# A change to a kernel

A Trainium2 kernel in raw Bass. Each change is traced through the code before it is run; then its result is given, and at the end why.

## The inputs

The reference program's inputs, by name, type and shape:

~~~text
x: float32 [3125, 256]
src: int32 [50000]
dst: int32 [50000]
L0_gnn_W1: float32 [3, 256, 256]
L0_gnn_b1: float32 [3, 256]
L0_gnn_W2: float32 [3, 256, 256]
L0_gnn_b2: float32 [3, 256]
L0_gnn_eps: float32 [3]
L0_gnn_gamma: float32 [3, 256]
L0_gnn_beta: float32 [3, 256]
L0_mix_w_qkv: float32 [256, 768]
L0_mix_b_qkv: float32 [768]
L0_mix_norm_g: float32 [256]
L0_mix_norm_b: float32 [256]
L0_mix_w_fc1: float32 [256, 768]
L0_mix_b_fc1: float32 [768]
L0_mix_w_fc2: float32 [768, 256]
L0_mix_b_fc2: float32 [256]
L0_ffn_router_w: float32 [8, 256]
L0_ffn_w1: float32 [8, 256, 256]
L0_ffn_b1: float32 [8, 256]
L0_ffn_w2: float32 [8, 256, 256]
L0_ffn_b2: float32 [8, 256]
~~~

## The kernel

This version passes the check below. Parts that the changes do not touch are left out, as marked.

~~~python
import math
import concourse.bass as bass
from concourse import mybir
from contextlib import ExitStack
def pipelined(eng, steps, count, unroll=2, head=2):
    lag = max(l for l, _ in steps)
    start = -(-(lag + head) // unroll) * unroll
    end = count // unroll * unroll
    def peeled(i):
        for l, fn in steps:
            if 0 <= i - l < count:
                fn(i - l, (i - l) % unroll, (i - l) // unroll)
# ... lines 13 to 23 left out
TOKEN_GROUPS = [14, 11]
def units_of(tiles):
# ... lines 26 to 32 stand in the diff
    fp16 = mybir.dt.float16
    fp8 = mybir.dt.float8e4
# ... lines 35 to 37 left out
    N, D = x.shape
    E = src.shape[0]
    L = gW1.shape[0]
    X = router_w.shape[0]
    F = w_fc1.shape[1]
    P = 125
    NT = N // P
    KD = D // 128
    KF = F // 128
    HD = 64
    ET = E // P
    CH = 4 * P
    NC = -(-N // CH)
    EPS = 1e-5
    KW = 17
    WIN = 128 * KW
# ... lines 54 to 57 left out
    assert NT * P == N and ET * P == E and NT == 4 * (NG - 1) + 1 and L == 3
    GROUPS = [(sum(TOKEN_GROUPS[:g]), n) for g, n in enumerate(TOKEN_GROUPS)]
    UNITS = [units_of(n) for n in TOKEN_GROUPS]
    group_of = [g for g, n in enumerate(TOKEN_GROUPS) for _ in range(n)]
    unit_base = [sum(UNITS[:g]) for g in range(len(GROUPS))]
# ... lines 63 to 69 stand in the diff
        def sb(name, shape, dt=fp32):
            return ctx.enter_context(nc.sbuf_tensor(name, shape, dt))
        def sem(name):
            return ctx.enter_context(nc.semaphore(name))
        def sems(name, n=2):
            return [ctx.enter_context(nc.semaphore(f"{name}{i}")) for i in range(n)]
        TABLE = -(-NT * NT * P // 4)
        HS = NT * D
        ident = sb("ident", [128, 128])
        zT = sb("zT", [128, KD, N])
        HsA = sb("HsA", [P, NT, 2, D], fp16)
# ... lines 81 to 88 stand in the diff
            def take(parts, *shape, dt=fp32):
                n = 1
                for d in shape:
                    n *= d
                words = n if dt in (fp32, i32) else (n + 1) // 2
                v = area[0:parts, where[0]:where[0] + words]
                where[0] += words
                assert where[0] <= end, (where, end)
                if dt != fp32:
                    v = v.bitcast(dt)[:, 0:n]
                if len(shape) == 2:
                    v = v.rearrange("p (a b) -> p a b", a=shape[0])
                if len(shape) == 3:
                    v = v.rearrange("p (a b c) -> p a b c", a=shape[0], b=shape[1])
                return v
            return take
        take = carve(small)
        eps8 = take(128, L)
        half = take(128, 1)
        st = take(P, 4, 6)
        mv = take(P, NT, 2)
# ... lines 110 to 118 stand in the diff
        rkcol = take(128, 1)
        badcol = take(128, 1)
        bad_f = take(1, 2)
# ... lines 122 to 137 stand in the diff
        tTt = take(128, 3, KD, P)
        W1 = take(128, KD, D)
        W2 = take(128, KD, D)
        b2bc = take(P, D)
        gabc = take(P, D)
# ... lines 143 to 151 stand in the diff
        rank8 = take(P, X)
# ... lines 153 to 160 stand in the diff
        below_q = zT[0:1, 1, 4 * TM:4 * TM + QM * X].rearrange("p (q x) -> p q x", x=X)
        free = 4 * TM + QM * X
# ... lines 163 to 168 stand in the diff
        gT = take(128, 2, KF, P)
        wqkv = take(128, KD, 3 * D)
# ... lines 171 to 194 left out
        base = take(P, 2, D)
# ... lines 196 to 215 left out
        take = carve(tokens, 0, 20 * D)
# ... lines 217 to 231 left out
        take = carve(arena, TABLE + 19 * D)
        OH = take(128, 2, (KW + 1) * NI, dt=fp16)
# ... lines 234 to 248 stand in the diff
        onehot = take(P, 2, N)
        s_lg, s_a, s_b, s_o1, s_o2 = take(P, X), take(P, X), take(P, X), take(P, X), take(P, X)
        s_col = take(P, 9)
        take = carve(rows_area)
        iota_n = take(P, N)
        rows = take(P, 2, D)
        src_sb = take(P, ET, dt=i32)
        dst_sb = take(P, ET, dt=i32)
# ... lines 257 to 259 left out
        bank = [ctx.enter_context(nc.psum_tensor(f"bank{i}", [128, 512], fp32)) for i in range(8)]
        s_const, s_clear, s_wld, s_eps = sem("s_const"), sem("s_clear"), sem("s_wld"), sem("s_eps")
        v_own, a_own, p_own = sem("v_own"), sem("a_own"), sem("p_own")
        x_ld, xn_st = sems("x_ld", 4), sem("xn_st")
        s_mv, s_rs, s_xn = sem("s_mv"), sem("s_rs"), sem("s_xn")
        s_xT, s_zT, s_G, s_hi, s_lo = sem("s_xT"), sem("s_zT"), sem("s_G"), sem("s_hi"), sem("s_lo")
        f_pe, f_dve, f_act = sem("f_pe"), sem("f_dve"), sem("f_act")
        w_ld, w_pool, w_dve, w_pe, w_win = sem("w_ld"), sem("w_pool"), sem("w_dve"), sem("w_pe"), sem("w_win")
        m_st, m_xf, m_xb, m_pre = sem("m_st"), sem("m_xf"), sem("m_xb"), sem("m_pre")
        m_mv, m_rs, m_hm, m_res, m_hT, m_hTs = sem("m_mv"), sem("m_rs"), sem("m_hm"), sem("m_res"), sem("m_hT"), sem("m_hTs")
        m_f1, m_g, m_f2, m_out = sem("m_f1"), sem("m_g"), sem("m_f2"), sem("m_out")
        b_oh, b_s4, b_ov, b_rank, b_x, b_rk, b_rkd, b_or = (sem("b_oh"), sem("b_s4"), sem("b_ov"), sem("b_rank"), sem("b_x"),
                                                            sem("b_rk"), sem("b_rkd"), sem("b_or"))
        b_v, b_vs, b_g, b_tab, b_ev, b_max = sem("b_v"), sem("b_vs"), sem("b_g"), sem("b_tab"), sem("b_ev"), sem("b_max")
        d_first, a_first, d_mm, a_add = sem("d_first"), sem("a_first"), sem("d_mm"), sem("a_add")
        l_w, l_m1, l_re, l_m2, l_pre, l_hb = sem("l_w"), sem("l_m1"), sem("l_re"), sem("l_m2"), sem("l_pre"), sem("l_hb")
        l_mv, l_rs, l_be, l_h, l_hi, l_lo = sem("l_mv"), sem("l_rs"), sem("l_be"), sem("l_h"), sem("l_hi"), sem("l_lo")
        l_hT, l_zT, l_xh = sem("l_hT"), sem("l_zT"), sem("l_xh")
# ... lines 278 to 289 stand in the diff
        q_go, q_mlp, q_moe = sem("q_go"), sem("q_mlp"), sem("q_moe")
        q_w, q_z, q_tab, q_iota, q_idx, q_oh, q_mm, q_add = (sem("q_w"), sem("q_z"), sem("q_tab"), sem("q_iota"), sem("q_idx"),
                                                             sem("q_oh"), sem("q_mm"), sem("q_add"))
        q_row = sems("q_row")
        past = {e.engine: sem(f"past_{n}") for n, e in (('sp', nc.sync), ('pe', nc.tensor), ('dve', nc.vector),
# ... lines 295 to 297 left out
        DENSE = 8 * NC - 8
        AT = [0, NT + 6, NT + 6 + DENSE]
        FIRST = [[t + 9 for t in range(NT)]] + [[AT[l] + (8 + t if t < 8 else min(4 + 8 * (t // 4) + t % 4, DENSE))
                                                 for t in range(NT)] for l in (1, 2)]
        UNIT_AT = AT[2] + DENSE + 2
        UNITS_A_TURN = 1
        TURNS = FIRST[2][NT - 1] + 7
        def due(l, turn):
            return [t for t in range(NT) if FIRST[l][t] == turn]
        def units_due(turn):
            if turn < UNIT_AT:
                return []
            first = (turn - UNIT_AT) * UNITS_A_TURN
            return list(range(first, first + UNITS_A_TURN)) if turn < TURNS - 1 else list(range(first, NUNIT + 4))
# ... lines 312 to 322 left out
        def tile_cols(t, n=1):
            return slice(t * P, (t + n) * P)
# ... lines 325 to 336 left out
        def unit_rows(areas, q):
            at = q - unit_base[unit_group[q]]
            return areas[unit_group[q]][at * 128:(at + 1) * 128, :]
        def group_end(t):
            g = group_of[t]
            return g if t == GROUPS[g][0] + GROUPS[g][1] - 1 else None
        def own(eng, s):
            count, at = [0], {}
            def mark(i, k=None):
                count[0] += 1
                at[k] = count[0]
                i.then_inc(s, 1)
                if k is None:
                    eng.wait_ge(s, count[0])
            def after(k):
                eng.wait_ge(s, at[k])
            return mark, after
        T_WIN = 2
# ... lines 355 to 361 stand in the diff
        @block.sync
        def _(sp):
            sp.dma_start(eps8[:, 0:L], geps.rearrange("(a l) -> a l", a=1).broadcast_to([128, L])).then_inc(s_eps, 16)
            def load_x(first, count, nth):
                rows = x[first * P:(first + count) * P, :].rearrange("(t p) d -> p t d", p=P)
                for r in (slice(0, WIDE), slice(WIDE, P)):
                    sp.dma_start(x_all[r, first:first + count, :], rows[r, :, :]).then_inc(x_ld[nth], 16)
# ... lines 369 to 384 left out
            sp.dma_start(bf2[:, :], b_fc2.rearrange("(a n) -> a n", a=1).broadcast_to([P, D])).then_inc(s_wld, 16)
            sp.wait_ge(w_pool, 1)
            sp.dma_start(dst_next[0:P - 1, :], dst[ET:E].rearrange("(p t) -> p t", t=ET)[:, 0:1]).then_inc(w_ld, 16)
            def layer_weights(l):
# ... lines 389 to 397 left out
                sp.dma_start(b2bc[:, :], gb2[l:l + 1, :].broadcast_to([P, D])).then_inc(l_w, 16)
# ... lines 399 to 403 left out
                sp.dma_start(gabc[:, :], ggamma[l:l + 1, :].broadcast_to([P, D])).then_inc(l_w, 16)
                sp.dma_start(bebc[:, :], gbeta[l:l + 1, :].broadcast_to([P, D])).then_inc(l_w, 16)
            for c in range(5):
                sp.wait_ge(s_xn, 5 * c + 5)
                sp.dma_start(h_dram[5 * c * P:5 * (c + 1) * P, :].rearrange("(t p) d -> p t d", p=P),
                             hrow[:, 5 * c:5 * c + 5, 0:D]).then_inc(xn_st, 16)
            layer_weights(0)
            sp.wait_ge(w_dve, 2)
            for j in range(NT):
                at = sp.value_load(start_i[0:1, j:j + 1], min_val=0, max_val=E - WIN)
                sp.dma_start(wsrc[:, j * KW:(j + 1) * KW], src[bass.ds(at, WIN)].rearrange("(p k) -> p k", p=128)).then_inc(w_win, 16)
                sp.dma_start(wdst[:, j * KW:(j + 1) * KW], dst[bass.ds(at, WIN)].rearrange("(p k) -> p k", p=128)).then_inc(w_win, 16)
            def mix_rows(area, first, n):
                return area[first * P:(first + n) * P, :].rearrange("(t p) d -> p t d", p=P)
# ... lines 418 to 427 stand in the diff
            sp.wait_ge(b_max, 1)
            sp.wait_ge(b_vs, NT)
            sp.wait_ge(m_st, 16 * 5)
            for c in range(5):
                sp.dma_start(x_all[:, 5 * c:5 * c + 5, :], mix_rows(acc_dram, 5 * c, 5)).then_inc(t_mix, 16)
            layer_weights(1)
            layer_weights(2)
            def load_expert(e, s):
                at = X - 1 - e
                sp.dma_start(wall[:, at, 0:2 * D].rearrange("p (k d) -> p k d", k=KD),
                             e_w1[e, :, :].rearrange("(k p) d -> p k d", p=128)).then_inc(s, 16)
                sp.dma_start(wall[:, at, 2 * D:4 * D].rearrange("p (k d) -> p k d", k=KD),
                             e_w2[e, :, :].rearrange("(k p) d -> p k d", p=128)).then_inc(s, 16)
                for k in range(KD):
                    sp.dma_start(wall[:, at, 4 * D + k:4 * D + k + 1],
                                 e_b1[e, k * 128:(k + 1) * 128].rearrange("(p a) -> p a", a=1)).then_inc(s, 16)
            sp.wait_ge(d_mm, KD * NC)
            for e in range(X - LATE):
                load_expert(e, e_w)
            sp.wait_ge(d_mm, 2 * KD * NC)
            for e in range(X - LATE, X):
                load_expert(e, e_late)
            for e in range(X):
                sp.dma_start(b2all[:, X - 1 - e, :], e_b2_rows[e:e + 1, :].broadcast_to([128, D])).then_inc(e_b2, 16)
            def load_unit(q):
                g = unit_group[q]
                if q == unit_base[g]:
# ... lines 455 to 472 stand in the diff
            with sp.If(slow):
                sp.sem_inc(q_go, 1)
# ... lines 475 to 477 left out
                for l in range(L):
                    if l:
                        sp.wait_ge(q_mlp, l * NT * SM * 16 + 16)
                    with sp.Fori(0, NT) as t:
                        sp.wait_ge(q_z, (l * NT + t) * 48 + 16)
                        alone(sp)
                        sp.dma_start(hin[:, :], h_dram[rows_of(t), :]).then_inc(q_z, 16)
# ... lines 485 to 513 left out
        def _(pe):
# ... lines 515 to 640 left out
            def first_sums(t, g):
                end = t == NT - 1
                w, at = (1, t) if end else (2, t - t % 2)
# ... lines 644 to 737 left out
            def token_ranks(g):
                first, n = GROUPS[g]
# ... lines 740 to 892 left out
        def _(dve):
            v = nc.vector
            mark, after = own(dve, v_own)
# ... lines 896 to 1103 left out
            def first_add(t):
                end = t == NT - 1
                w, at = (1, t) if end else (2, t - t % 2)
# ... lines 1107 to 1162 left out
            def token_constants():
                dve.wait_ge(g_bad, 1)
                for e in range(X):
                    v.memset(rank8[:, e:e + 1], float(X - e))
# ... lines 1167 to 1170 left out
                dve.wait_ge(r_const, 1)
            def x2(t):
# ... lines 1173 to 1188 stand in the diff
                lg = logits[:, first:first + n, :]
                r8 = by_row(rank8, n)
# ... lines 1191 to 1200 left out
                step(v.tensor_tensor(a, a, r8, ALU.mult))
                step(v.reduce_max(top[3], a, AX.X))
# ... lines 1203 to 1208 stand in the diff
                a, b, o1, o2 = [r[:, 0:n, :] for r in rt]
                total = bank[4][0:P, n * X:n * X + X]
                tiles, cum, begin = te[:, 1, :], te[:, 2, :], te[:, 3, :]
                step(v.tensor_scalar(te[:, 0, :], total, 63.5, 1.0 / 128, ALU.add, ALU.mult))
                step(v.tensor_scalar(te[:, 0, :], te[:, 0, :], MAGIC, None, ALU.add))
                step(v.tensor_scalar(tiles, te[:, 0, :], MAGIC, None, ALU.subtract))
                step(v.tensor_tensor(pre8[:, :, :], tri8[:, :, :], by_row(tiles, X), ALU.mult))
                step(v.reduce_sum(cum, pre8[:, :, :], AX.X))
                step(v.tensor_tensor(begin, cum, tiles, ALU.subtract))
# ... lines 1218 to 1223 left out
                v.tensor_copy(pos[:, :, first:first + n], posf[:, :, first:first + n]).then_inc(r_pos, 1)
# ... lines 1225 to 1231 left out
                v.tensor_copy(units[0:1, g, 0:Q], q_e).then_inc(u_map, 1)
            slot = {}
            def unit_w(q):
                g = unit_group[q]
                if q == unit_base[g]:
                    dve.wait_ge(u_map, g + 1)
                if q == 0:
                    dve.wait_ge(e_w, 16 * 4 * (X - LATE))
                    dve.wait_ge(d_mm, 2 * KD * NC)
                if q == 1:
                    dve.wait_ge(e_late, 16 * 4 * LATE)
                if q >= 3:
# ... lines 1244 to 1259 stand in the diff
                r = slice(first, first + n)
                dve.wait_ge(r_p, g + 1)
                step(v.tensor_scalar(wrec[:, r], expd[:, r], 1.0, None, ALU.add))
                step(v.reciprocal(wts[:, 0, r], wrec[:, r]))
                step(v.tensor_tensor(wts[:, 1, r], expd[:, r], wts[:, 0, r], ALU.mult))
            def combine(t):
                if t == GROUPS[group_of[t]][0]:
# ... lines 1267 to 1278 stand in the diff
            for turn in range(TURNS):
                j, t0 = turn, turn - 3
# ... lines 1281 to 1335 left out
                if 0 <= turn - AT[1] - 1 < 20:
                    for k in range(2 * (turn - AT[1] - 1) + 1, 2 * (turn - AT[1] - 1) + 3):
                        if k * WORDS < TABLE:
# ... lines 1339 to 1343 left out
                for t in due(2, turn - 5):
                    if group_end(t) is not None:
                        choose(group_end(t))
# ... lines 1347 to 1352 stand in the diff
                    if 0 <= q - 2 < NUNIT:
                        unit_y(q - 2)
                        combine_beside(q - 2)
            for t in range(GROUPS[1][0], NT):
                combine(t)
            slow = dve.value_load(bad[0:1, 0:1], min_val=0, max_val=1)
            with dve.If(slow):
                dve.sem_inc(q_go, 1)
                dve.wait_ge(q_go, 5)
                for l in range(L):
                    with dve.Fori(0, NT) as t:
                        dve.wait_ge(q_z, ((l * NT + t) * 3 + 2) * 16 + 16)
                        alone(dve)
                        v.tensor_copy(zT[:, :, rows_of(t)], bank[0][:, 0:KD * P].rearrange("p (k n) -> p k n", k=KD)).then_inc(q_z, 16)
# ... lines 1367 to 1371 left out
                    for f in range(KD):
                        def one(t, s, turn):
                            if not (isinstance(t, int) and t < 2):
                                dve.wait_ge(q_mm, (l * KD + f) * ET + t - 1)
                            v.tensor_scalar(onehot[:, s, :], iota_n, dst_f[:, bass.ds(t, 1)], 0.125, ALU.is_equal, ALU.mult).then_inc(q_oh, 1)
# ... lines 1377 to 1427 left out
        def _(act):
            a = nc.scalar
            mark, after = own(act, a_own)
# ... lines 1431 to 1441 left out
            for b in range(KD):
                for hh in range(2):
                    r = slice(hh * HD, (hh + 1) * HD)
                    i = a.activation(attn[r, b, r], bank[7][r, b * 128 + hh * HD:b * 128 + (hh + 1) * HD], ACT.Exp,
                                     bias=amax[r, b:b + 1], scale=float(HD) ** -0.5, accum_out=asum[r, b:b + 1])
# ... lines 1447 to 1452 left out
            def mix_gelu(t):
# ... lines 1454 to 1456 left out
                for m in range(KF):
                    i = a.activation(gT[:, t % 2, m, :], bank[4 + 2 * (t % 2) + m // 4][:, tile_cols(m % 4)], ACT.Gelu,
                                     bias=b1p[:, m:m + 1])
# ... lines 1460 to 1480 left out
            def evict(j, g):
# ... lines 1482 to 1484 left out
                a.activation(table[:, j, 4 * g:4 * g + w, :].rearrange("p i d -> p (i d)"),
                             bank[2 + n % 2][0:P, 0:w * P], ACT.Copy, scale=0.125, saturate=False).then_inc(b_ev, 1)
            def relu1(l, t):
# ... lines 1488 to 1492 left out
                for m in range(KD):
                    i = a.activation(tTs[:, n % 2, m, :], bank[6][:, tile_cols(m)], ACT.Relu, bias=b1c[:, m:m + 1], scale=8.0)
                i.then_inc(l_re, 1)
            def normed(t):
                act.wait_ge(l_rs, t + 1)
                a.activation(pre[:, t % 2, :], pre[:, t % 2, :], ACT.Identity, bias=nb[:, t % 2:t % 2 + 1],
                             scale=rs[:, t:t + 1]).then_inc(l_xh, 1)
# ... lines 1500 to 1505 stand in the diff
            def z_next(l, t):
                n = l * NT + t
                act.wait_ge(l_hT, n + 1)
                a.activation(zT[:, :, tile_cols(t)], bank[7 if l == 0 else 5][:, 0:KD * P].rearrange("p (k n) -> p k n", k=KD), ACT.Copy).then_inc(l_zT, 1)
# ... lines 1510 to 1514 left out
            def tok_lgs(t):
                act.wait_ge(t_lg, t + 1)
# ... lines 1517 to 1522 stand in the diff
                    act.wait_ge(u_m1, q - 1)
                a.activation(xT[:, q % 2, :, :].rearrange("p k n -> p (k n)"), bank[0][:, 0:KD * 128], ACT.Copy).then_inc(u_xT, 1)
            def unit_g(q):
# ... lines 1526 to 1528 left out
                for m in range(KD):
                    i = a.activation(gTe[:, q % 2, m, :], bank[1 + q % 2][:, m * 128:(m + 1) * 128], ACT.Gelu,
                                     bias=wcur[:, q % 3, 4 * D + m:4 * D + m + 1])
                i.then_inc(u_g, 1)
            for turn in range(TURNS):
# ... lines 1534 to 1559 left out
                for q in units_due(turn):
                    if q < NUNIT:
# ... lines 1562 to 1567 stand in the diff
                act.sem_inc(q_go, 1)
                act.wait_ge(q_go, 5)
                for l in range(L):
                    act.wait_ge(q_w, WL * (l + 1))
                    with act.Fori(0, NT) as t:
                        act.wait_ge(q_mlp, ((l * NT + t) * SM + 2) * 16 + 16)
                        for m in range(KD):
                            i = a.activation(tTs[:, 0, m, :], bank[0][:, tile_cols(m)], ACT.Relu, bias=b1c[:, m:m + 1], scale=8.0)
# ... lines 1576 to 1578 left out
                with act.Fori(0, NT) as t:
                    act.wait_ge(q_moe, (t * SX + 10) * 16 + 16)
                    a.activation(tTs[:, 0, :, :].rearrange("p k n -> p (k n)"), bank[0][:, 0:KD * P], ACT.Copy).then_inc(q_moe, 16)
                    for e in range(X):
                        act.wait_ge(q_moe, (t * SX + 32 + 5 * e) * 16 + 16)
                        for m in range(KD):
                            i = a.activation(tTs[:, 1, m, :], bank[0][:, tile_cols(m)], ACT.Gelu,
                                             bias=wall[:, X - 1 - e, 4 * D + m:4 * D + m + 1])
                        i.then_inc(q_moe, 16)
        @block.gpsimd
        def _(pool):
            g = nc.gpsimd
            mark, after = own(pool, p_own)
# ... lines 1592 to 1595 left out
            g.affine_select(out=ident[:, :], in_=ident[:, :], compare_op=ALU.not_equal, fill=1.0, base=0,
                            pattern=[[-1, 128]], channel_multiplier=1).then_inc(s_const, 1)
            pool.wait_ge(s_const, 5)
            def rsqrt(r, e, m):
                mark(g.tensor_scalar(e, m, EPS, None, ALU.add))
                return g.tensor_tensor(r, e, half[0:P, :], ALU.pow)
# ... lines 1602 to 1607 stand in the diff
            for t in range(NT):
                norm_rs(t)
# ... lines 1610 to 1620 left out
            def mix_rs(t):
                pool.wait_ge(m_mv, t + 1)
                rsqrt(rs[:, t:t + 1], ve[:, t:t + 1], mv[:, t, 1:2]).then_inc(m_rs, 1)
            def mix_res(t):
                pool.wait_ge(m_pre, t + 1)
                after(("r1", t))
                g.tensor_tensor(x_all[:, t, :], x_all[:, t, :], mpre[:, t % 2, :], ALU.add).then_inc(m_res, 1)
# ... lines 1628 to 1644 left out
            g.affine_select(out=tri[:, :], in_=tri[:, :], compare_op=ALU.is_gt, fill=0.0, base=0,
                            pattern=[[1, 128]], channel_multiplier=-1).then_inc(w_pool, 1)
            pool.wait_ge(w_pool, 3)
            step = mark
            def hb(l, t):
# ... lines 1650 to 1653 left out
                g.tensor_tensor(hrow[:, t, 0:D], hrow[:, t, 0:D], b2bc[:, :], ALU.add).then_inc(l_hb, 1)
            def ln_rs(l, t):
                n = l * NT + t
                pool.wait_ge(l_mv, n + 1)
                rsqrt(rs[:, t:t + 1], ve[:, t:t + 1], mv[:, t, 1:2]).then_inc(l_rs, 1)
# ... lines 1659 to 1666 left out
            def h_low(l, t):
                n = l * NT + t
                pool.wait_ge(l_hi, n + 1)
                Hs = hs_of(l + 1)
                g.tensor_tensor(Hs[:, t, 1, :], hrow[:, t, 0:D], Hs[:, t, 0, :], ALU.subtract).then_inc(l_lo, 1)
# ... lines 1672 to 1680 stand in the diff
                pool.wait_ge(s_clear, 3)
                g.affine_select(out=trie[:, :], in_=trie[:, :], compare_op=ALU.is_gt, fill=0.0, base=0,
                                pattern=[[1, 128]], channel_multiplier=-1).then_inc(r_pool, 1)
                pool.wait_ge(r_pool, 1)
            def second_weight(n):
                first, tiles = GROUPS[n]
                pool.wait_ge(r_d, n + 1)
                g.tensor_tensor(expd[:, first:first + tiles], euler[:, 0:tiles], lead[:, first:first + tiles], ALU.pow).then_inc(r_p, 1)
            def scatter(t, k):
                n = group_of[t]
                if t == 0 and k == 0:
                    pool.wait_ge(u_fill, 16 * NFILL)
                if t == GROUPS[n][0] and k == 0:
# ... lines 1694 to 1718 stand in the diff
                for t in due(0, turn - 1):
                    ln_first(t)
# ... lines 1721 to 1736 left out
                    token_constants()
                if turn == first_end + 6:
# ... lines 1739 to 1752 stand in the diff
                pool.sem_inc(q_go, 1)
                pool.wait_ge(q_go, 5)
                pool.dma_start(src_sb[:, :], src.rearrange("(p t) -> p t", p=P)).then_inc(q_tab, 16)
                pool.dma_start(dst_sb[:, :], dst.rearrange("(p t) -> p t", p=P)).then_inc(q_tab, 16)
                g.iota(iota_n, pattern=[[1, N]], base=0, channel_multiplier=0,
                       allow_small_or_imprecise_dtypes=True).then_inc(q_iota, 1)
                pool.wait_ge(q_tab, 32)
                for l in range(L):
                    pool.wait_ge(q_z, (l + 1) * NT * 48 + 16)
                    for f in range(KD):
                        def edge_rows(t, s, turn):
# ... lines 1764 to 1766 left out
                            g.tensor_copy(idx[:, s:s + 1], src_sb[:, bass.ds(t, 1)]).then_inc(q_idx, 1)
                            pool.wait_ge(q_idx, (l * KD + f) * ET + t + 1)
                            alone(pool)
                            g.indirect_dma_start(out=rows[:, s, :], out_offset=None, in_=h_dram,
                                                 in_offset=bass.IndirectOffsetOnAxis(ap=idx[:, s:s + 1], axis=0)).then_inc(q_row[s], 16)
# ... lines 1772 to 1790 left out
def kernel(**inputs):
# ... lines 1792 to 1796 left out
    arrays, args = {}, []
    for name in _INS:
        a = _np.ascontiguousarray(inputs[name])
        arrays[f"in_{name}"] = a
        args.append(nc.dram_tensor(f"in_{name}", a.shape, _mybir.dt.from_np(a.dtype), kind="ExternalInput").ap())
    shape = tuple(inputs['x'].shape)
    fp32 = _mybir.dt.float32
# ... lines 1804 to 1812 stand in the diff
~~~

## The check

Each version is built for the chip and then run in the instruction-level simulator with its race detector on. The run must end, and the outputs must be finite and agree with the reference within bounds. A version can fail by a data race, a semaphore race, a deadlock, NaN or inf, wrong values, a read of memory that it has not written, or a refusal by the build. The simulator fills memory that was never written with NaN and refuses most reads of bytes that still belong to an earlier tile. The race detector takes semaphore waits and drains, with what follows from them, as order. Queue order serves between TensorE's matmuls and transposes, except in the row-tile case below; on another engine it does not order a compute instruction's write after an earlier compute instruction's read, whatever the distance. It also counts as data races, when nothing orders them, two engines on one PSUM bank and 32-partition quadrant, reads included; two matmuls from different row tiles of one tiling mode into one bank and quadrant; and two Pool instructions in which different Q7 cores both read or both write the same 16 partitions, the cores being counted from each operand's start partition. A wait on an engine's compute instruction covers its earlier compute instructions. Most reads of SBUF or PSUM bytes last written under another tensor's name are refused, padding included.

## Change 1, to the kernel above

~~~diff
--- before.py
+++ after.py
@@ -26,7 +26,7 @@
     return (2 * tiles * P_TOK + N_EXP * 127) // 128
 def graph_block_kernel(nc, x, src, dst, gW1, gb1, gW2, gb2, geps, ggamma, gbeta,
                        w_qkv, b_qkv, norm_g, norm_b, w_fc1, b_fc1, w_fc2, b_fc2,
-                       router_w, e_w1, e_b1, e_w2, e_b2_rows, out, h_dram, acc_dram, xs_drams, ys_drams):
+                       router_w, e_w1, e_b1, e_w2, e_b2_rows, out, h_dram, acc_dram, xs_drams, y_dram):
     fp32 = mybir.dt.float32
     i32 = mybir.dt.int32
     u8 = mybir.dt.uint8
@@ -63,7 +63,7 @@
     unit_group = [g for g, n in enumerate(UNITS) for _ in range(n)]
     NUNIT = sum(UNITS)
     UW = 4 * D + KD
-    XS = 6
+    XS, YS = 6, 12
     ctx = ExitStack()
     with ctx:
         ctx.enter_context(nc.allow_non_contiguous_dma(reason="biases as columns, a few hundred elements"))
@@ -81,8 +81,8 @@
         arena = sb("arena", [128, TABLE + HS])
         rows_area = sb("rows_area", [128, NT * (D + 1)])
         tokens = sb("tokens", [128, NT * D])
-        work = sb("work", [128, 4348])
-        small = sb("small", [128, 330])
+        work = sb("work", [128, 4104])
+        small = sb("small", [128, 325])
         def carve(area, at=0, end=None):
             where = [at]
             end = area.shape[1] if end is None else end
@@ -110,9 +110,9 @@
         ve = take(P, NT)
         rs = take(P, NT)
         st2 = take(P, 2, 6)
-        mv2 = take(P, 2, 2)
+        mv2 = take(P, NT, 2)
         ve2 = take(P, 2)
-        rs2 = take(P, 2)
+        rs2 = take(P, NT)
         nb = take(P, 2)
         b1c = take(128, KD)
         sorted_ok = take(1, 1)
@@ -122,16 +122,13 @@
         bad = take(1, 1, dt=i32)
         rwT = take(128, KD, X)
         euler = take(P, max(TOKEN_GROUPS))
-        lead = take(P, NT)
-        expd = take(P, NT)
-        wrec = take(P, NT)
         hrow = rows_area[0:P, :].rearrange("p (t d) -> p t d", t=NT)
         table8 = arena[0:P, 0:TABLE].bitcast(fp8)
         table = table8[:, 0:NT * NT * P].rearrange("p (j i d) -> p j i d", j=NT, i=NT)
         table_words = arena[0:P, 0:TABLE].bitcast(i32)
         HsB = arena[0:P, TABLE:TABLE + HS].bitcast(fp16).rearrange("p (t a d) -> p t a d", t=NT, a=2)
+        tok = hrow
         x_all = tokens[0:P, :].rearrange("p (t d) -> p t d", t=NT)
-        tok = x_all
         take = carve(work)
         pre = take(P, 2, D)
         tTs = take(128, 2, KD, P)
@@ -143,9 +140,6 @@
         bebc = take(P, D)
         folded = carve(work, 3554)(P, 489, dt=i32)
         logits = take(P, NT, X)
-        wts = take(P, 2, NT)
-        posf = take(P, 2, NT)
-        pos = take(P, 2, NT, dt=i32)
         picks = take(P, NT * X, dt=fp16)
         trie = take(128, 128, dt=fp16)
         ones_e = take(128, 128, dt=fp16)
@@ -153,8 +147,6 @@
         tri8 = take(P, X, X)
         QM = max(UNITS)
         iota_q = take(1, QM)
-        unit_e = take(1, QM)
-        units = take(1, len(GROUPS), QM, dt=i32)
         TM = max(TOKEN_GROUPS)
         rt = [zT[0:P, 0, k * TM * X:(k + 1) * TM * X].rearrange("p (t x) -> p t x", x=X) for k in range(4)]
         tops = zT[0:P, 1, 0:4 * TM].rearrange("p (a t) -> p a t", a=4)
@@ -163,6 +155,17 @@
         pre8 = zT[0:P, 1, free:free + X * X].rearrange("p (a x) -> p a x", a=X)
         te = zT[0:P, 1, free + X * X:free + X * X + 4 * X].rearrange("p (a x) -> p a x", a=4)
         assert 4 * TM * X <= 4 * P and free + X * X + 4 * X <= 4 * P
+        take = carve(zT[:, 0, 4 * P:8 * P])
+        lead = take(P, NT)
+        expd = take(P, NT)
+        wrec = take(P, NT)
+        wts = take(P, 2, NT)
+        posf = take(P, 2, NT)
+        pos = take(P, 2, NT, dt=i32)
+        unit_e = take(1, QM)
+        units = take(1, len(GROUPS), QM, dt=i32)
+        c0 = take(P, NT)
+        c1 = take(P, NT)
         take = carve(arena)
         ones_row = take(1, 128)
         hmT = take(128, 2, KD, P)
@@ -234,15 +237,18 @@
         S2 = take(128, (KW + 2) * NI, dt=fp16)
         S4 = take(128, 2, KW * NI, dt=fp16)
         OHR = take(128, KW, NI, dt=fp16)
+        zeros = arena[:, TABLE:TABLE + D]
+        spare = arena[:, TABLE + D:TABLE + D + NUNIT]
         WALL = TABLE + HS - X * UW
         wall = arena[:, WALL:].rearrange("p (x w) -> p x w", x=X)
         LATE = -(-(TABLE - WALL) // UW)
         take = carve(arena, 0, WALL)
-        xs = take(128, XS, D)
+        xs = take(128, XS, D + 1)
         xT = take(128, 2, KD, 128)
         gTe = take(128, 2, KD, 128)
         wcur = take(128, 3, UW)
-        ys = take(128, XS, D)
+        ys = take(128, YS, D)
+        to = take(128, YS, dt=i32)
         yg = take(P, 4, 2, D)
         b2all = take(128, X, D)
         take = carve(tokens)
@@ -278,12 +284,14 @@
         g_col, g_row, g_bad = sem("g_col"), sem("g_row"), sem("g_bad")
         t_mix, t_mv, t_rs, t_t, t_T = sem("t_mix"), sem("t_mv"), sem("t_rs"), sem("t_t"), sem("t_T")
         t_Ts, t_lg, t_lgs, t_acc = sem("t_Ts"), sem("t_lg"), sem("t_lgs"), sem("t_acc")
+        t_c = sem("t_c")
         r_const, r_pool, r_M, r_d, r_p, r_rk, r_pos = (sem("r_const"), sem("r_pool"), sem("r_M"), sem("r_d"), sem("r_p"),
                                                       sem("r_rk"), sem("r_pos"))
         u_fill, u_map, u_sc = sem("u_fill"), sem("u_map"), sems("u_sc")
+        u_zero, u_to = sem("u_zero"), sem("u_to")
         e_w, e_late, e_rw = sem("e_w"), sem("e_late"), sem("e_rw")
         e_b2 = sem("e_b2")
-        u_ld, u_st = sems("u_ld", XS), sems("u_st", XS)
+        u_ld, u_st = sems("u_ld", XS), sems("u_st", YS)
         u_T, u_xT, u_w, u_m1, u_g, u_m2, u_y = (sem("u_T"), sem("u_xT"), sem("u_w"), sem("u_m1"), sem("u_g"), sem("u_m2"),
                                                 sem("u_y"))
         y_ld, y_acc, x_out = sems("y_ld", 4), sem("y_acc"), sem("x_out")
@@ -355,7 +363,7 @@
         NW = 9
         WL = 6 * 16
         WIDE = 120
-        NFILL = sum(-(-a.shape[0] // N) for a in xs_drams)
+        NFILL = 2 * len(GROUPS)
         LWN = L * NT
         SM, SX = 14, 32 + 5 * X
         block = ctx.enter_context(nc.Block())
@@ -418,10 +426,11 @@
             for c in range(5):
                 sp.wait_ge(m_out, 5 * c + 5)
                 sp.dma_start(mix_rows(acc_dram, 5 * c, 5), x_all[:, 5 * c:5 * c + 5, :]).then_inc(m_st, 16)
-            for area in xs_drams:
-                for r in range(0, area.shape[0], N):
-                    w = min(N, area.shape[0] - r)
-                    sp.dma_start(area[r:r + w, :], x[0:w, :]).then_inc(u_fill, 16)
+            sp.wait_ge(u_zero, 2)
+            for area, first, n in zip(xs_drams, unit_base, UNITS):
+                rows = area.rearrange("(q p) d -> p q d", p=128)
+                sp.dma_start(rows[:, :, 0:D], zeros.rearrange("p (a d) -> p a d", a=1).broadcast_to([128, n, D])).then_inc(u_fill, 16)
+                sp.dma_start(rows[:, :, D:D + 1], spare[:, first:first + n].rearrange("p (q a) -> p q a", a=1)).then_inc(u_fill, 16)
             for k in range(KD):
                 sp.dma_start(rwT[:, k, :], router_w[:, k * 128:(k + 1) * 128].rearrange("e p -> p e")).then_inc(e_rw, 16)
             sp.wait_ge(b_tab, NT * NG)
@@ -455,18 +464,34 @@
                     sp.wait_ge(u_sc[g], 32 * GROUPS[g][1])
                 if q >= XS:
                     sp.wait_ge(u_T, q - XS + 1)
+                    sp.wait_ge(u_to, q - XS + 1)
                 sp.dma_start(xs[:, q % XS, :], unit_rows(xs_drams, q)).then_inc(u_ld[q % XS], 16)
-            def store_unit(q):
-                sp.wait_ge(u_y, q + 1)
-                sp.dma_start(unit_rows(ys_drams, q), ys[:, q % XS, :]).then_inc(u_st[q % XS], 16)
-            for i in range(NUNIT + XS + 2):
-                if i - XS - 2 >= 0:
-                    store_unit(i - XS - 2)
-                if i < NUNIT:
-                    load_unit(i)
-            for t in range(NT):
+            y_rows = y_dram[0:2 * N, :].rearrange("(k n) d -> n k d", k=2)
+            def load_results(t):
+                g = group_of[t]
+                if t == GROUPS[g][0]:
+                    for i in range(YS):
+                        last = unit_base[g] + UNITS[g] - 1
+                        sp.wait_ge(u_st[i], 16 * ((last - i) // YS + 1))
+                if t >= 4:
+                    sp.wait_ge(y_acc, t - 3)
+                for r in (slice(0, WIDE), slice(WIDE, P)):
+                    sp.dma_start(yg[r, t % 4, :, :], y_rows[t * P + r.start:t * P + r.stop, :, :]).then_inc(y_ld[t % 4], 16)
+            def store_out(t):
                 sp.wait_ge(y_acc, t + 1)
-                sp.dma_start(out[tile_cols(t), :], hrow[:, t, 0:D]).then_inc(x_out, 16)
+                sp.dma_start(out[tile_cols(t), :], x_all[:, t, :]).then_inc(x_out, 16)
+            beside = {}
+            for t in range(GROUPS[0][1]):
+                beside.setdefault(unit_base[1] + 8 + t * (UNITS[1] - 8) // GROUPS[0][1], []).append(t)
+            for q in range(NUNIT):
+                load_unit(q)
+                for t in beside.get(q, []):
+                    load_results(t)
+            for t in range(GROUPS[1][0], NT):
+                load_results(t)
+                store_out(t - GROUPS[1][0])
+            for t in range(GROUPS[1][1], NT):
+                store_out(t)
             sp.wait_ge(g_bad, 1)
             slow = sp.value_load(bad[0:1, 0:1], min_val=0, max_val=1)
             sp.wait_ge(x_out, 16 * NT)
@@ -1173,16 +1198,14 @@
                 n = 2 * NT + t
                 dve.wait_ge(l_h, n + 1)
                 dve.wait_ge(t_mix, 16 * 5)
-                step(v.tensor_tensor(hrow[:, t, 0:D], hrow[:, t, 0:D], tok[:, t, :], ALU.add))
+                step(v.tensor_tensor(x_all[:, t, :], hrow[:, t, 0:D], x_all[:, t, :], ALU.add))
                 if t >= 2:
                     dve.wait_ge(t_mv, t - 1)
-                step(v.bn_stats(st2[:, t % 2, :], hrow[:, t, 0:D]))
-                if t >= 2:
-                    dve.wait_ge(t_t, t - 1)
-                v.bn_aggr(mv2[:, t % 2, :], st2[:, t % 2, :]).then_inc(t_mv, 1)
+                step(v.bn_stats(st2[:, t % 2, :], x_all[:, t, :]))
+                v.bn_aggr(mv2[:, t, :], st2[:, t % 2, :]).then_inc(t_mv, 1)
             def tok_n(t):
                 dve.wait_ge(t_rs, t + 1)
-                v.tensor_scalar(tok[:, t, :], hrow[:, t, 0:D], mv2[:, t % 2, 0:1], rs2[:, t % 2:t % 2 + 1], ALU.subtract, ALU.mult).then_inc(t_t, 1)
+                v.tensor_scalar(tok[:, t, 0:D], x_all[:, t, :], mv2[:, t, 0:1], rs2[:, t:t + 1], ALU.subtract, ALU.mult).then_inc(t_t, 1)
             def choose(g):
                 first, n = GROUPS[g]
                 dve.wait_ge(t_lgs, first + n)
@@ -1203,6 +1226,11 @@
                 step(v.tensor_tensor(o2, a, by_tile(top[3], n), ALU.is_equal))
                 v.tensor_tensor(picks[:, first * X:(first + n) * X].rearrange("p (t x) -> p t x", x=X), o1, o2, ALU.add).then_inc(r_M, 1)
                 v.tensor_tensor(lead[:, first:first + n], top[1], top[0], ALU.subtract).then_inc(r_d, 1)
+            def add_token(g):
+                first, n = GROUPS[g]
+                r = slice(first, first + n)
+                v.scalar_tensor_tensor(c0[:, r], mv2[:, r, 0:1].rearrange("p t a -> p (t a)"), -1.0, rs2[:, r], ALU.mult, ALU.mult)
+                v.tensor_scalar(c1[:, r], rs2[:, r], 1.0, None, ALU.add).then_inc(t_c, 1)
             def place(g):
                 first, n = GROUPS[g]
                 dve.wait_ge(r_rk, g + 1)
@@ -1244,16 +1272,22 @@
                     dve.wait_ge(u_m2, q - 2)
                     dve.wait_ge(u_g, q - 2)
                 slot[q] = dve.value_load(units[0:1, g, q - unit_base[g]:q - unit_base[g] + 1], min_val=0, max_val=X - 1)
+                dve.wait_ge(u_ld[q % XS], 16 * (q // XS + 1))
+                if q >= YS:
+                    dve.wait_ge(u_st[q % YS], 16 * (q // YS))
+                elif q == 0:
+                    dve.wait_ge(a_add, 2 * NC * KD)
+                v.tensor_copy(to[:, q % YS:q % YS + 1], xs[:, q % XS, D:D + 1]).then_inc(u_to, 1)
                 alone(dve)
                 v.tensor_copy(wcur[:, q % 3, :], wall[:, bass.ds(slot[q], 1), :].rearrange("p a w -> p (a w)")).then_inc(u_w, 1)
             def unit_y(q):
                 dve.wait_ge(u_m2, q + 1)
                 if q == 0:
                     dve.wait_ge(e_b2, 16 * X)
-                if q >= XS:
-                    dve.wait_ge(u_st[q % XS], 16 * (q // XS))
+                if q >= YS:
+                    dve.wait_ge(u_st[q % YS], 16 * (q // YS))
                 alone(dve)
-                v.tensor_tensor(ys[:, q % XS, :], bank[(3, 7)[q % 2]][:, 0:D],
+                v.tensor_tensor(ys[:, q % YS, :], bank[(3, 7)[q % 2]][:, 0:D],
                                 b2all[:, bass.ds(slot[q], 1), :].rearrange("p a d -> p (a d)"), ALU.add).then_inc(u_y, 1)
             def weights(g):
                 first, n = GROUPS[g]
@@ -1267,12 +1301,12 @@
                     weights(group_of[t])
                 dve.wait_ge(y_ld[t % 4], 32 * (t // 4 + 1))
                 dve.wait_ge(t_acc, t + 1)
-                acc = hrow[:, t, 0:D]
+                acc = x_all[:, t, :]
                 step(v.scalar_tensor_tensor(acc, yg[:, t % 4, 0, :], wts[:, 0, t:t + 1], acc, ALU.mult, ALU.add))
                 v.scalar_tensor_tensor(acc, yg[:, t % 4, 1, :], wts[:, 1, t:t + 1], acc, ALU.mult, ALU.add).then_inc(y_acc, 1)
             def combine_beside(q):
                 first, n = GROUPS[0]
-                at, room = q - unit_base[1] - 5, UNITS[1] - 5
+                at, room = q - unit_base[1] - 10, UNITS[1] - 10
                 for i in range(n):
                     if i * room // n == at:
                         combine(first + i)
@@ -1347,6 +1381,7 @@
                 for t in due(2, turn - 6):
                     if group_end(t) is not None:
                         place(group_end(t))
+                        add_token(group_end(t))
                 for q in units_due(turn):
                     if q < NUNIT:
                         unit_w(q)
@@ -1500,6 +1535,8 @@
             def relu2(l, t):
                 n = l * NT + t
                 act.wait_ge(l_be, n + 1)
+                if n == 0:
+                    act.wait_ge(u_fill, 16 * NFILL)
                 a.activation(hrow[:, t, 0:D], pre[:, n % 2, :], ACT.Relu).then_inc(l_h, 1)
                 if l < 2:
                     a.activation(hs_of(l + 1)[:, t, 0, :], pre[:, n % 2, :], ACT.Relu).then_inc(l_hi, 1)
@@ -1517,6 +1554,9 @@
                 if t == 0:
                     act.wait_ge(r_const, 1)
                 a.activation(logits[:, t, :], bank[5][0:P, 0:X], ACT.Copy).then_inc(t_lgs, 1)
+            def tok_acc(t):
+                act.wait_ge(t_c, group_of[t] + 1)
+                a.activation(x_all[:, t, :], x_all[:, t, :], ACT.Identity, bias=c0[:, t:t + 1], scale=c1[:, t:t + 1]).then_inc(t_acc, 1)
             def unit_xT(q):
                 act.wait_ge(u_T, q + 1)
                 if q >= 2:
@@ -1562,6 +1602,9 @@
                         unit_xT(q)
                     if 0 <= q - 1 < NUNIT:
                         unit_g(q - 1)
+                    for t in (2 * q - 20, 2 * q - 19):
+                        if 0 <= t < NT:
+                            tok_acc(t)
             act.wait_ge(g_bad, 1)
             slow = act.value_load(bad[0:1, 0:1], min_val=0, max_val=1)
             with act.If(slow):
@@ -1602,6 +1645,8 @@
             def norm_rs(t):
                 pool.wait_ge(s_mv, t + 1)
                 rsqrt(rs[:, t:t + 1], ve[:, t:t + 1], mv[:, t, 1:2]).then_inc(s_rs, 1)
+            g.memset(zeros, 0.0).then_inc(u_zero, 1)
+            g.iota(spare, pattern=[[128, NUNIT]], base=2 * N, channel_multiplier=1, allow_small_or_imprecise_dtypes=True).then_inc(u_zero, 1)
             g.memset(dst_next[:, :], N).then_inc(w_pool, 1)
             g.iota(wbase[:, :].rearrange("p (j k) -> p j k", k=KW), pattern=[[P, NT], [0, KW]], base=0, channel_multiplier=0,
                    allow_small_or_imprecise_dtypes=True).then_inc(w_pool, 1)
@@ -1672,9 +1717,10 @@
             def tok_rs(t):
                 pool.wait_ge(t_mv, t + 1)
                 s = t % 2
-                rsqrt(rs2[:, s:s + 1], ve2[:, s:s + 1], mv2[:, s, 1:2]).then_inc(t_rs, 1)
+                rsqrt(rs2[:, t:t + 1], ve2[:, s:s + 1], mv2[:, t, 1:2]).then_inc(t_rs, 1)
             def token_constants():
                 pool.wait_ge(g_bad, 1)
+                g.iota(hrow[:, :, D:D + 1], pattern=[[P, NT], [0, 1]], base=0, channel_multiplier=1, allow_small_or_imprecise_dtypes=True)
                 g.memset(euler[:, :], math.e)
                 g.iota(iota_q[:, :], pattern=[[1, QM]], base=0, channel_multiplier=0, allow_small_or_imprecise_dtypes=True)
                 g.memset(trie[:, :], 1.0).then_inc(s_clear, 1)
@@ -1694,25 +1740,23 @@
                     pool.wait_ge(r_pos, n + 1)
                 g.indirect_dma_start(out=xs_drams[n], out_offset=bass.IndirectOffsetOnAxis(ap=pos[:, k, t:t + 1], axis=0),
                                      in_=tok[:, t, :], in_offset=None).then_inc(u_sc[n], 16)
-            def tok_acc(t):
-                pool.wait_ge(t_t, t + 1)
-                g.tensor_tensor(hrow[:, t, 0:D], hrow[:, t, 0:D], tok[:, t, :], ALU.add).then_inc(t_acc, 1)
-            def gather(t):
-                n = group_of[t]
-                if t == GROUPS[n][0]:
-                    for s in range(XS):
-                        last = unit_base[n] + UNITS[n] - 1
-                        pool.wait_ge(u_st[s], 16 * ((last - s) // XS + 1))
-                if t >= 4:
-                    pool.wait_ge(y_acc, t - 3)
-                for k in range(2):
-                    g.indirect_dma_start(out=yg[:, t % 4, k, :], out_offset=None, in_=ys_drams[n],
-                                         in_offset=bass.IndirectOffsetOnAxis(ap=pos[:, k, t:t + 1], axis=0)).then_inc(y_ld[t % 4], 16)
-            waiting = [(t, k) for t in range(GROUPS[0][1]) for k in range(2)]
+            def unit_out(q):
+                pool.wait_ge(u_y, q + 1)
+                g.indirect_dma_start(out=y_dram, out_offset=bass.IndirectOffsetOnAxis(ap=to[:, q % YS:q % YS + 1], axis=0),
+                                     in_=ys[:, q % YS, :], in_offset=None).then_inc(u_st[q % YS], 16)
+            def second_place(n):
+                first, tiles = GROUPS[n]
+                pool.wait_ge(u_sc[n], 16 * tiles)
+                ids = tok[:, first:first + tiles, D:D + 1]
+                mark(g.tensor_scalar(ids, ids, float(N), None, ALU.add))
+            out_units = 0
+            waiting = [(t, k) for k in range(2) for t in range(GROUPS[0][1])]
             first_end = FIRST[2][GROUPS[0][1] - 1]
             def some_scatters(n, turn):
                 if turn > first_end + 6:
                     for t, k in waiting[:n]:
+                        if (t, k) == (0, 1):
+                            second_place(0)
                         scatter(t, k)
                     del waiting[:n]
             for turn in range(TURNS):
@@ -1739,14 +1783,25 @@
                     second_weight(0)
                 if turn == UNIT_AT - 1:
                     some_scatters(len(waiting), turn)
+                if turn < TURNS - 1:
+                    for q in units_due(turn):
+                        if q >= 3:
+                            unit_out(q - 3)
+                            out_units += 1
             second_weight(1)
-            for t in range(GROUPS[1][0], NT):
-                for k in range(2):
-                    scatter(t, k)
-            for t in range(NT):
-                tok_acc(t)
-            for t in range(NT):
-                gather(t)
+            second = [(t, k) for k in range(2) for t in range(GROUPS[1][0], NT)]
+            for n, (t, k) in enumerate(second):
+                if n == GROUPS[1][1]:
+                    for q in range(2):
+                        unit_out(out_units)
+                        out_units += 1
+                    second_place(1)
+                scatter(t, k)
+                if n % 2:
+                    unit_out(out_units)
+                    out_units += 1
+            for q in range(out_units, NUNIT):
+                unit_out(q)
             pool.wait_ge(g_bad, 1)
             slow = pool.value_load(bad[0:1, 0:1], min_val=0, max_val=1)
             with pool.If(slow):
@@ -1804,9 +1859,9 @@
     args.append(nc.dram_tensor("out_x", shape, fp32, kind="ExternalOutput").ap())
     args.append(nc.dram_tensor("h_rows", shape, fp32, kind="Internal").ap())
     args.append(nc.dram_tensor("acc_rows", shape, fp32, kind="Internal").ap())
-    for name in ("xs", "ys"):
-        args.append([nc.dram_tensor(f"{name}_rows{g}", (128 * units_of(n), shape[1]), fp32, kind="Internal").ap()
-                     for g, n in enumerate(TOKEN_GROUPS)])
+    args.append([nc.dram_tensor(f"xs_rows{g}", (128 * units_of(n), shape[1] + 1), fp32, kind="Internal").ap()
+                 for g, n in enumerate(TOKEN_GROUPS)])
+    args.append(nc.dram_tensor("y_rows", (2 * shape[0] + 128 * sum(map(units_of, TOKEN_GROUPS)), shape[1]), fp32, kind="Internal").ap())
     graph_block_kernel(nc, *args)
     r = _run(nc, [arrays], core_ids=[0])
     return r.results[0]["out_x"]
~~~

### Trace

**Step 1. The hunks.**
- Signature and DRAM: `ys_drams` becomes one `y_dram` of 2N + 128·NUNIT rows. `xs_drams` rows grow to D+1.
- `YS = 12` for `ys`, `to` and `u_st`.
- `work` 4348→4104, `small` 330→325. `mv2` and `rs2` become per tile.
- `lead` to `units`, plus `c0` and `c1`, move into `zT[:, 0, 4P:8P]`. `tok` becomes `hrow`.
- `zeros` and `spare` lie in arena at TABLE. New semaphores are `t_c`, `u_zero`, `u_to`.
- SP: fill from `zeros`/`spare`, `load_results`, `store_out`, and a `u_to` wait.
- DVE: `x2`, `tok_n`, `add_token`, the copy into `to`, `combine`.
- ACT: a `u_fill` wait in `relu2`, and `tok_acc`.
- Pool: `zeros`/`spare` writes, an id iota, `second_place`, `unit_out`; the gathers go.

**Step 2. Space.** KD=2, D=256, X=8 and NT=25 make `work` 3554 words up to `bebc`, which matches the literal 3554. Then logits 200, picks 100, trie 64, ones_e 64, rank8 8, tri8 64, iota_q 35 give 4089 ≤ 4104. UNITS are 4516//128=35 and 3766//128=29, so NUNIT=64. The zT carve takes 75+150+35+70+50=380 of 500. `small` changes by 46+23−75. Arena, with TABLE=19532, has WALL=17724; 1542+512+512+3078+3072+12+2048+2048=12824 fits. The sizes close.

**Step 3. Does `folded` now collide?** It covers 3554..4043, now including rank8 and part of tri8. Both `token_constants` bodies begin with a wait on `g_bad`. The producer of `g_bad` is left out; `bad` derives from this stage, and no printed line contradicts the wait.

**Step 4. zT columns 4P:8P.** These hold tiles 4 to 7 for layer 2. `choose(0)` waits `t_lgs` ≥ 14, so logits of tile 13 exist, hence the earlier PE work on tiles 4 to 7 is finished. `lead` follows that wait; Pool's `expd` follows `r_d`. Ordered.

**Step 5. `zeros` and `spare`.** Pool writes them early, and SP waits `u_zero` ≥ 2. HsB tiles 0 and 1 overlay them. `relu2` at n=0 waits 16·NFILL=64, and the two groups give 2·2·16=64. `h_low` waits `l_hi` behind that. Could ACT deadlock there, since SP fills only after `m_out` ≥ 25? Layer 0 starts at turn 9, while the mix buffers (`gT`) occupy the start of arena, which the table's rows take over. The mix therefore precedes; its exact loop is left out. The hidden arena carve might reach TABLE, but no printed line shows it.

**Step 6. `tok = hrow`.** `x2` puts the sum in `x_all`, then `tok_n` writes `hrow[:, t, 0:D]`; its own read is closed by `step`. Removal of the `t_t` wait concerns `mv2` slots, which are now per tile. `ve2[s]` still has two slots: is Pool's write at t after its pow read at t−2? The `mark` at t−1 waits on a later Pool instruction, covering that pow. `st2` retains `t_mv` ≥ t−1.

**Step 7. Token ids.** The iota gives 125t+p in column D. Pool later waits `s_clear` ≥ 3, whose memset follows the iota, before any scatter. `second_place(0)` waits `u_sc[0]` ≥ 16·14, all k=0 scatters, then adds N under `mark`. The list is k-major, so (0,1) comes exactly fifteenth. For group 1, n=11 is the first k=1 entry and the wait is 16·11. The SP load waits 32·tiles. Spare ids run from 6250 to 6250+8191=14441, the last of 14442 rows; fp32 holds them exactly.

**Step 8. `to` and `ys`.** `unit_w(q)` waits `u_ld`, then copies. At q=12 it waits `u_st[0]` ≥ 16, so `unit_out(0)` has read `to` and `ys`. `unit_out` waits `u_y` q+1; that DVE instruction follows the `to` copy. SP reloads xs only after both `u_T` and `u_to`. Each count belongs to one slot whose next DMA comes after its own wait, so increments do not mix.

**Step 9. Can Pool and DVE lock?** NC=7, DENSE=48, AT=[0,31,79], UNIT_AT=129, TURNS=134. Turn 132 has q=3, so Pool issues `unit_out(0)`; DVE made `unit_y(0)` at q=2. Turn 133 on DVE runs `place(1)` before q=4 onward, so the `r_pos` wait is met. In the second loop n=1,3,5,7,9 issue units 1 to 5, n=11 issues 6, 7 and then 8, and n=21 issues 13. All are group 0 and need no group 1 load. `unit_w(15)` needs `unit_out(3)`, already issued. Unit 35 waits for the scatters, which are then all issued. No cycle.

**Step 10. SP against `combine`.** `load_results(t)` comes at q=43+21t//14 and `combine(t)` at DVE trip 47+19t//14. For t=0 that is 43 and 47; for t=13, 62 and 64. The reuse wait `y_acc` ≥ t−3 needs `combine(t-4)`: t=4 at SP 49 against DVE 47, t=13 at 62 against 59. The wait for group 0 uses (34−i)//12+1: 3 for i=0..10, 2 for i=11, correct. `y_ld` gains 32 per tile. Stores cover 0..10, then 11..24.

**Step 11. `y_dram` is shared by groups.** SP reads group 0 rows while Pool scatters group 1 units into the same tensor. Is that a race? The rows differ: token rows of the other group and spare rows. Two scatters into one `xs_drams[n]` were already unordered, and the Trainium skill says that two DMAs on one engine are not ordered; a detector that took the whole tensor would have flagged those. So actual rows should count. The risk remains but is limited.

**Step 12. `tok_acc`.** x·(1+rs) − mean·rs equals x plus its norm. ACT waits `t_c`, whose instruction follows `tok_n` and `c0`; q=10..22 covers t=0..24. `combine` waits `t_acc`. The operands are [P,1] bias and scale in SBUF, which ACTIVATE takes.

**Step 13. Weighing.** No fault follows from the printed lines. The riskiest new access is `y_rows` read beside `unit_out` of group 1, closed by `sp.wait_ge(u_st[i], ...)` for the group's own rows and by distinct ids for the others. The forecast is that the version passes.

Verdict before the run: it passes the check (chance of passing: 74 in 100).

### Result

The version passed the check. It also gave the right result on a Trainium2 chip.

## Why change 1 passed

A near version failed with a data race:

~~~text
RaceCondition: Single-core race (core 0)
WRITE(y_rows) without proper synchronization with prior op WRITE(y_rows) that updates u_st3 to 16, but this WRITE only waited on u_st3 >= 0. Both are SDMA packets (numbered per (queue, engine) ring, over the whole run, in the order their producers registered them): prior is packet #37 on SWDGE queue 0 (qPoolDynamic) engine 15; current is packets on SWDGE queue 0 (qPoolDynamic) engines 14,15 (#46 on engine 0): one is a single packet on engine 15 and the other is sprayed over several engines, of which that one is not known to move, alone, the bytes both touch, so no ring position is credited. Re [cut]
[cut]
~~~

From that version to this one (the hunks that bear on the fault; 2 others are left out):

~~~diff
--- before.py
+++ after.py
@@ -238,5 +238,6 @@
         S4 = take(128, 2, KW * NI, dt=fp16)
         OHR = take(128, KW, NI, dt=fp16)
-        zeros = carve(arena, TABLE)(128, D + 1)
+        zeros = arena[:, TABLE:TABLE + D]
+        spare = arena[:, TABLE + D:TABLE + D + NUNIT]
         WALL = TABLE + HS - X * UW
         wall = arena[:, WALL:].rearrange("p (x w) -> p x w", x=X)
@@ -426,8 +427,9 @@
                 sp.wait_ge(m_out, 5 * c + 5)
                 sp.dma_start(mix_rows(acc_dram, 5 * c, 5), x_all[:, 5 * c:5 * c + 5, :]).then_inc(m_st, 16)
-            sp.wait_ge(u_zero, 1)
-            for area in xs_drams:
-                sp.dma_start(area.rearrange("(q p) d -> p q d", p=128),
-                             zeros.rearrange("p (a d) -> p a d", a=1).broadcast_to([128, area.shape[0] // 128, D + 1])).then_inc(u_fill, 16)
+            sp.wait_ge(u_zero, 2)
+            for area, first, n in zip(xs_drams, unit_base, UNITS):
+                rows = area.rearrange("(q p) d -> p q d", p=128)
+                sp.dma_start(rows[:, :, 0:D], zeros.rearrange("p (a d) -> p a d", a=1).broadcast_to([128, n, D])).then_inc(u_fill, 16)
+                sp.dma_start(rows[:, :, D:D + 1], spare[:, first:first + n].rearrange("p (q a) -> p q a", a=1)).then_inc(u_fill, 16)
             for k in range(KD):
                 sp.dma_start(rwT[:, k, :], router_w[:, k * 128:(k + 1) * 128].rearrange("e p -> p e")).then_inc(e_rw, 16)
@@ -1645,4 +1647,5 @@
                 rsqrt(rs[:, t:t + 1], ve[:, t:t + 1], mv[:, t, 1:2]).then_inc(s_rs, 1)
             g.memset(zeros, 0.0).then_inc(u_zero, 1)
+            g.iota(spare, pattern=[[128, NUNIT]], base=2 * N, channel_multiplier=1, allow_small_or_imprecise_dtypes=True).then_inc(u_zero, 1)
             g.memset(dst_next[:, :], N).then_inc(w_pool, 1)
             g.iota(wbase[:, :].rearrange("p (j k) -> p j k", k=KW), pattern=[[P, NT], [0, KW]], base=0, channel_multiplier=0,
@@ -1718,5 +1721,5 @@
             def token_constants():
                 pool.wait_ge(g_bad, 1)
-                g.iota(hrow[:, :, D:D + 1], pattern=[[P, NT], [0, 1]], base=1, channel_multiplier=1, allow_small_or_imprecise_dtypes=True)
+                g.iota(hrow[:, :, D:D + 1], pattern=[[P, NT], [0, 1]], base=0, channel_multiplier=1, allow_small_or_imprecise_dtypes=True)
                 g.memset(euler[:, :], math.e)
                 g.iota(iota_q[:, :], pattern=[[1, QM]], base=0, channel_multiplier=0, allow_small_or_imprecise_dtypes=True)
@@ -1859,5 +1862,5 @@
     args.append([nc.dram_tensor(f"xs_rows{g}", (128 * units_of(n), shape[1] + 1), fp32, kind="Internal").ap()
                  for g, n in enumerate(TOKEN_GROUPS)])
-    args.append(nc.dram_tensor("y_rows", (1 + 2 * shape[0], shape[1]), fp32, kind="Internal").ap())
+    args.append(nc.dram_tensor("y_rows", (2 * shape[0] + 128 * sum(map(units_of, TOKEN_GROUPS)), shape[1]), fp32, kind="Internal").ap())
     graph_block_kernel(nc, *args)
     r = _run(nc, [arrays], core_ids=[0])
~~~

The place most likely to break was write against write in `y_dram`. Several `unit_out` scatters are in flight at once. Each signals only its own `u_st[q % YS]`, and no wait for one's completion stands before the next, so those in flight together may write only different rows.

Token rows have unique ids: 125t+p, with N added by `second_place`. Padding rows keep whatever id the fill left in column D. Here that is `g.iota(spare, pattern=[[128, NUNIT]], base=2 * N, channel_multiplier=1, ...)`, copied into `rows[:, :, D:D + 1]`. The ids run from 6250 to 14441, each used once, inside 14442 rows.

In the near version the fill put zero in that column and tokens began at `base=1`, so every padding row went to row 0 of `y_rows`. The message fits: a `WRITE(y_rows)` against the write that raises `u_st3` to 16, with the later one having waited only for `u_st3 >= 0`. The prior write is `unit_out(3)`; the other is likely a later `unit_out`, as the message does not name it. Its `base=1` and its `1 + 2 * shape[0]` rows suggest that `load_results` there read from row 1 on, so that row 0 was likely never read; those lines are not printed, and the effect on a chip is not run.

The rule, from message and Trainium skill: the writes of two DMAs on one queue are not ordered, and by the skill scatter indices must be unique within one DMA.

The trace in hindsight. The forecast was right. Steps 7 and 11 decided it, but only in part: step 7 recounts the spare ids to 14441 and step 11 relies on distinct rows. Neither asks what two padding writes would do to one row. Step 13 names the `y_rows` read beside `unit_out` as riskiest; the near run shows it was two scatters writing one row.

Recounted and holding: 4089 words, 380 words, 12824 words, 64 for `u_fill`, turns 129 and 134, trips 43/47 and 62/64, units 1 to 13.

Steps 3 and 5 rest on left-out lines (the source of `g_bad`, the mix loop, the hidden arena carve). Step 11 guesses that the detector judges by rows. The pass settles these doubts for the simulator.

To carry over. When gathers by position become scatters by a carried row id, check what id the padding rows hold. If several scatters are in flight unordered, no two of them may write padding rows to one target row, even where nobody reads it.
